# A change to a kernel

A Trainium2 kernel in Tile for eight cores. Each change is traced through the code before it is run; then its result is given, and at the end why.

## The inputs

From the reference program:

~~~python
kernel_name = 'mk_prb_d1_jaxref_r8_92d24f'
~~~

The reference program's inputs, by name, type and shape, before any split over the cores:

~~~text
L0_attn_x: bfloat16 [2, 1024, 128]
L0_attn_in_proj_w: bfloat16 [4, 384, 128]
L0_attn_in_proj_b: bfloat16 [4, 384]
L0_attn_out_proj_w: bfloat16 [4, 128, 128]
L0_attn_out_proj_b: bfloat16 [4, 128]
L0_attn_ffn1_w: bfloat16 [4, 512, 128]
L0_attn_ffn1_b: bfloat16 [4, 512]
L0_attn_ffn2_w: bfloat16 [4, 128, 512]
L0_attn_ffn2_b: bfloat16 [4, 128]
L0_attn_ln1_w: bfloat16 [4, 128]
L0_attn_ln1_b: bfloat16 [4, 128]
L0_attn_ln2_w: bfloat16 [4, 128]
L0_attn_ln2_b: bfloat16 [4, 128]
L0_attn_final_w: bfloat16 [128]
L0_attn_final_b: bfloat16 [128]
L0_ffn_router_w: bfloat16 [128, 8]
L0_ffn_router_b: bfloat16 [8]
L0_ffn_w1: bfloat16 [8, 128, 512]
L0_ffn_b1: bfloat16 [8, 512]
L0_ffn_w2: bfloat16 [8, 512, 128]
L0_ffn_b2: bfloat16 [8, 128]
~~~

## The kernel

This version passes the check below. Lines that stand in the diff are not repeated here, as marked.

~~~python
import math
import concourse.bass as bass
import concourse.tile as tile
from concourse import mybir
BF = mybir.dt.bfloat16
F32 = mybir.dt.float32
I32 = mybir.dt.int32
U32 = mybir.dt.uint32
ALU = mybir.AluOpType
ACT = mybir.ActivationFunctionType
# ... lines 11 to 16 stand in the diff
SLOTS = [(0,), (1,), (2,), (3,), (4,), (5, 6, 7)]
EXPERTS = {0: [0, 1], 1: [2, 3], 2: [4, 5], 3: [6, 7]}
def nq(kb):
    return 128 - 16 * kb
def input_shard_spec():
    return {}
def kernel(tc, ins, outs):
    nc = tc.nc
    out = outs[0]
    g = {k[3:]: v for k, v in ins.items()}
    with (
        tc.sbuf_pool(name="const", bufs=1) as cp,
        tc.sbuf_pool(name="recv", bufs=1) as rp,
        tc.sbuf_pool(name="work", bufs=2) as wp,
        tc.psum_pool(name="ps_s", bufs=2) as ps_s,
        tc.psum_pool(name="ps_o", bufs=2) as ps_o,
        tc.psum_pool(name="ps_m", bufs=2) as ps_m,
        tc.manual_schedule(engines={ET.Activation, ET.PE, ET.Pool}),
    ):
        def misc(dt=F32, name="misc"):
            return ps_m.tile([128, 2048 // (4 if dt == F32 else 2)], dt, name=name, tag="misc")
        def edge(b, dt, name):
            if b == 1:
                return misc(dt, name)
            return ps_o.tile([128, 2048 // (4 if dt == F32 else 2)], dt, name=name, tag="o")
        pid_sp = nc.sync.partition_id()
        pid_v = nc.vector.partition_id()
        xin = cp.tile([128, NB, 128], BF, name="xin")
        for b in range(NB):
            src = g["attn_x"][b].rearrange("(k c j) d -> c k j d", k=8, c=8, j=16)
            nc.sync.dma_start(out=xin[:, b], in_=src[bass.ds(pid_sp, 1)])
        wi_n = cp.tile([128, L, 3, 128], BF, name="wi_n")
        nc.scalar.dma_start(out=wi_n[:, 0], in_=g["attn_in_proj_w"][0].rearrange("(c o) d -> o c d", c=3))
        vec_n = cp.tile([8, 128], BF, name="vec_n")
        nc.scalar.dma_start(out=vec_n[0:4, :], in_=g["attn_ln1_w"][:, :])
        nc.scalar.dma_start(out=vec_n[4:8, :], in_=g["attn_ln1_b"][:, :])
        pb_n = cp.tile([4, 384], BF, name="pb_n")
        nc.scalar.dma_start(out=pb_n[:], in_=g["attn_in_proj_b"][:, :])
        wo_n = cp.tile([128, L, 128], BF, name="wo_n")
        nc.sync.dma_start(out=wo_n[:], in_=g["attn_out_proj_w"][:, :, :].rearrange("l o i -> o l i"))
        vec2_n = cp.tile([56, 128], BF, name="vec2_n")
        nc.sync.dma_start(out=vec2_n[0:16, :], in_=g["attn_ffn1_b"].rearrange("l (c f) -> (l c) f", c=4))
        nc.sync.dma_start(out=vec2_n[16:48, :], in_=g["ffn_b1"].rearrange("e (c f) -> (e c) f", c=4))
        nc.sync.dma_start(out=vec2_n[48:52, :], in_=g["attn_ln2_w"][:, :])
        nc.sync.dma_start(out=vec2_n[52:56, :], in_=g["attn_ln2_b"][:, :])
        w1_n = cp.tile([128, L, 4, 128], BF, name="w1_n")
        w2_n = cp.tile([128, L, 512], BF, name="w2_n")
        nc.sync.dma_start(out=w1_n[:, 0], in_=g["attn_ffn1_w"][0].rearrange("(c f) d -> f c d", c=4))
        nc.sync.dma_start(out=w2_n[:, 0], in_=g["attn_ffn2_w"][0])
        bo_bc = cp.tile([128, L, 128], BF, name="bo_bc")
        nc.sync.dma_start(out=bo_bc[:], in_=g["attn_out_proj_b"][:, :].partition_broadcast(128))
        rw = cp.tile([128, NE], BF, name="rw")
        nc.sync.dma_start(out=rw[:], in_=g["ffn_router_w"][:, :])
        rb = cp.tile([128, NE], BF, name="rb")
        nc.sync.dma_start(out=rb[:], in_=g["ffn_router_b"][:].partition_broadcast(128))
        b2_bc = cp.tile([128, L, 128], BF, name="b2_bc")
        nc.sync.dma_start(out=b2_bc[:], in_=g["attn_ffn2_b"][:, :].partition_broadcast(128))
        mb2 = cp.tile([NE, 128], BF, name="mb2")
        nc.sync.dma_start(out=mb2[:], in_=g["ffn_b2"][:, :])
        fb = cp.tile([128, 128], BF, name="fb")
        nc.sync.dma_start(out=fb[:], in_=g["attn_final_b"][:].partition_broadcast(128))
        w1e = cp.tile([128, NE, 512], BF, name="w1e")
        w2e = cp.tile([128, NE, 4, 128], BF, name="w2e")
        def load_experts(es):
            for e in es:
                nc.sync.dma_start(out=w1e[:, e], in_=g["ffn_w1"][e])
                nc.sync.dma_start(out=w2e[:, e], in_=g["ffn_w2"][e].rearrange("(c f) d -> f c d", c=4))
        def load_layer(l):
            nc.sync.dma_start(out=wi_n[:, l], in_=g["attn_in_proj_w"][l].rearrange("(c o) d -> o c d", c=3))
            nc.sync.dma_start(out=w1_n[:, l], in_=g["attn_ffn1_w"][l].rearrange("(c f) d -> f c d", c=4))
            nc.sync.dma_start(out=w2_n[:, l], in_=g["attn_ffn2_w"][l])
        load_experts([0, 1])
        load_layer(1)
        load_experts([2, 3])
        load_layer(2)
        load_layer(3)
        load_experts([4, 5, 6, 7])
        fw = cp.tile([128, 128], BF, name="fw")
        nc.sync.dma_start(out=fw[:], in_=g["attn_final_w"][:].partition_broadcast(128))
        neg_half = cp.tile([128, 4], F32, name="neg_half")
        nc.gpsimd.memset(neg_half[:], -0.5)
        ident = cp.tile([128, 128], BF, name="ident")
        nc.gpsimd.memset(ident[:], 1.0)
        nc.gpsimd.affine_select(out=ident[:], in_=ident[:], compare_op=ALU.is_equal, fill=0.0,
                                base=0, pattern=[[-1, 128]], channel_multiplier=1)
# ... lines 102 to 109 stand in the diff
                       allow_small_or_imprecise_dtypes=True)
# ... lines 111 to 120 stand in the diff
            mv = wp.tile([128, 2], F32, name=f"mv{tagp}", tag=f"mv{tagp}")
            nc.vector.bn_aggr(mv[:], st[:])
            return mv
        def ln_apply(x, mv, out_t, tagp):
            ve = wp.tile([128, 1], F32, name=f"ve{tagp}", tag=f"ve{tagp}")
            nc.vector.tensor_scalar(ve[:], mv[:, 1:2], EPS, None, ALU.add)
            rs = wp.tile([128, 1], F32, name=f"rs{tagp}", tag=f"rs{tagp}")
            nc.gpsimd.tensor_tensor(rs[:], ve[:], neg_half[:, 0:1], ALU.pow)
# ... lines 129 to 136 stand in the diff
        bob = cp.tile([128, L, 128], F32, name="bob")
        wiU = cp.tile([128, L, 384], BF, name="wiU")
        wiT = cp.tile([128, L, 384], BF, name="wiT")
        woT = cp.tile([128, L, 128], BF, name="woT")
# ... lines 141 to 155 stand in the diff
            nc.vector.tensor_copy(vec2T[:], p[:, 0:56])
            nc.vector.tensor_copy(vec2B[:], p[:, 52:56])
        def prep_in(l):
            p = misc(BF, "wip")
            for c in range(3):
# ... lines 161 to 176 stand in the diff
            nc.tensor.transpose(p[:, 0:128], wo_n[:, l], ident[:])
            nc.vector.tensor_copy(woT[:, l], p[:, 0:128])
        def prep_ob(l):
            p = misc(F32, "wob")
            nc.tensor.matmul(p[:, 0:128], bv[:, l], woT[:, l], start=True, stop=True)
            nc.vector.tensor_add(bob[:, l], p[:, 0:128], bo_bc[:, l])
        def prep_w1(l):
            p = misc(BF, "w1p")
            for c in range(4):
                nc.tensor.transpose(p[:, 128 * c:128 * c + 128], w1_n[:, l, c], ident[:])
            nc.vector.tensor_copy(w1U[:, l], p[:, 0:512])
            nc.vector.tensor_scalar(w1T[:, l], w1U[:, l], vec2T[:, 48 + l:49 + l], None, ALU.mult)
        def prep_w1b(l):
            p = misc(F32, "w1b")
            for c in range(4):
                nc.tensor.matmul(p[:, c:c + 1], w1U[:, l, 128 * c:128 * c + 128], vec2B[:, l:l + 1],
                                 start=True, stop=True)
            nc.vector.tensor_add(b1T[:, l], p[:, 0:4], vec2T[:, 4 * l:4 * l + 4])
        def prep_w2(l):
            p = misc(BF, "w2p")
# ... lines 197 to 214 stand in the diff
                    ln(xres[b][:], xh[:], f"a{b}")
                    yield
                p = edge(b, BF, "xhTp")
                nc.tensor.transpose(p[:, 0:128], xh[:], ident[:])
                xT = wp.tile([128, 128], BF, name=f"xT{b}", tag=f"xT{b}")
# ... lines 220 to 245 stand in the diff
                xb = wp.tile([128, 128], F32, name=f"xb{b}", tag=f"xb{b}")
                nc.gpsimd.tensor_add(xb[:], xres[b][:], bob[:, l])
                xresb[b] = xb
# ... lines 249 to 255 stand in the diff
                    n = nq(kb)
# ... lines 257 to 263 stand in the diff
            def expo(b, kbs, gp):
                s = sbuf_s.pop((b, kbs, gp))
                off = 0
                for kb in kbs:
                    n = nq(kb)
                    pt = P[kb]
                    nc.scalar.activation(
# ... lines 271 to 283 stand in the diff
                for kb in kbs:
                    for h in range(8 * gp, 8 * gp + 8):
                        nc.tensor.matmul(o[:, VW * h:VW * h + VW], P[kb][:, h, :],
                                         vr[l][b][:, 144 * kb + 9 * h:144 * kb + 9 * h + VW],
# ... lines 288 to 297 stand in the diff
                nc.tensor.transpose(p[:, 0:128], at[:].rearrange("p h d -> p (h d)"), ident[:])
                aT = wp.tile([128, 128], BF, name=f"aT{b}", tag=f"aT{b}")
                nc.vector.tensor_copy(aT[:], p[:, 0:128])
                yield
                p = misc(F32, "yp")
                nc.tensor.matmul(p[:, 0:128], aT[:], woT[:, l], start=True, stop=True)
                x1 = wp.tile([128, 128], F32, name=f"x1{b}", tag=f"x1{b}")
                nc.vector.tensor_add(x1[:], p[:, 0:128], xresb[b][:])
                xh = wp.tile([128, 128], BF, name=f"yh{b}", tag=f"yh{b}")
                mv = ln_stats(x1[:], f"b{b}")
                yield
                ln_apply(x1[:], mv, xh[:], f"b{b}")
                yield
                p = misc(BF, "yhTp")
                nc.tensor.transpose(p[:, 0:128], xh[:], ident[:])
                xT = wp.tile([128, 128], BF, name=f"yT{b}", tag=f"yT{b}")
                nc.vector.tensor_copy(xT[:], p[:, 0:128])
                yield
                hp = misc(F32, "hp")
                for c in range(4):
                    nc.tensor.matmul(hp[:, 128 * c:128 * c + 128], w1T[:, l, 128 * c:128 * c + 128], xT[:],
                                     start=True, stop=True)
                x1b = wp.tile([128, 128], F32, name=f"x1b{b}", tag=f"x1b{b}")
                nc.gpsimd.tensor_add(x1b[:], x1[:], b2_bc[:, l])
                res[b] = (x1b, hp)
                yield
            def post2(l, b, x1, hp):
                gT = wp.tile([128, 512], BF, name=f"gT{b}", tag=f"gT{b}")
                for c in range(4):
                    nc.scalar.activation(gT[:, 128 * c:128 * c + 128], hp[:, 128 * c:128 * c + 128], ACT.Gelu,
                                         bias=b1T[:, l, c:c + 1])
                yield
                p = edge(b, F32, "fp")
                for c in range(4):
                    nc.tensor.matmul(p[:, 0:128], gT[:, 128 * c:128 * c + 128], w2T[:, l, c],
                                     start=(c == 0), stop=(c == 3))
                x2 = wp.tile([128, 128], F32, name=f"x2{b}", tag=f"x2{b}")
                nc.vector.tensor_add(x2[:], p[:, 0:128], x1[:])
                xres[b] = x2
                if l + 1 < L:
                    yield from qkv_send(l + 1, b)
                    bias_res(l + 1, b)
                else:
                    yield from final(b)
            def final(b):
                mv = ln_stats(xres[b][:], f"f{b}")
                xc = wp.tile([128, 128], F32, name=f"xc{b}", tag=f"xc{b}")
                ve = wp.tile([128, 1], F32, name=f"vef{b}", tag=f"vef{b}")
                nc.vector.tensor_scalar(ve[:], mv[:, 1:2], EPS, None, ALU.add)
                rs = wp.tile([128, 1], F32, name=f"rsf{b}", tag=f"rsf{b}")
                nc.gpsimd.tensor_tensor(rs[:], ve[:], neg_half[:, 0:1], ALU.pow)
                nc.vector.scalar_tensor_tensor(xc[:], xres[b][:], mv[:, 0:1], fw[:], ALU.subtract, ALU.mult)
                yield
                xs = wp.tile([128, 128], BF, name=f"xs{b}", tag=f"xs{b}")
                nc.vector.scalar_tensor_tensor(xs[:], xc[:], rs[:], acc[b][:], ALU.mult, ALU.add)
                sem = cc.sems[2 * L * NB + b]
                cc.remote_dma_broadcast_einops(fin[b][:], xs[:], remote_sem=sem,
                                               repeat="R (k j) f -> S (k R) j f", sizes={"k": 8})
                cc.wait_inc(sem, 16, acquire=[fin[b][:]])
                dst = out[b].rearrange("(p j) d -> p j d", j=16)
                nc.sync.dma_start(out=dst, in_=fin[b][:])
                yield
            xn = [cp.tile([128, 128], F32, name=f"xn{b}") for b in range(NB)]
            acc = [cp.tile([128, 128], F32, name=f"acc{b}") for b in range(NB)]
            xnT = cp.tile([128, NB, 128], BF, name="xnT")
            xnTf = cp.tile([128, NB, 128], F32, name="xnTf")
            gates = [cp.tile([128, NE], F32, name=f"gate{b}") for b in range(NB)]
            startup = tc.manual_schedule(engines={ET.DVE})
# ... lines 366 to 389 stand in the diff
            vv = cp.tile([128, 2, NB], F32, name="vv")
            for b in range(NB):
                st = wp.tile([128, 6], F32, name="st0", tag="st0")
                nc.vector.bn_stats(st[:], xin[:, b])
                nc.vector.bn_aggr(mvs[:, b], st[:])
            nc.vector.tensor_scalar(vv[:, 0], mvs[:, :, 1], 1.0 + EPS, EPS * EPS, ALU.mult, ALU.add)
            nc.vector.tensor_scalar(vv[:, 1], mvs[:, :, 1], EPS, None, ALU.add)
            rss = cp.tile([128, 2, NB], F32, name="rss")
# ... lines 398 to 404 stand in the diff
                nc.gpsimd.memset(P[kb][:, :, 0:16 * kb], 0.0)
# ... lines 406 to 415 stand in the diff
                                        ALU.subtract, ALU.mult)
            qkv0 = [qkv_send(0, b, xh0[b]) for b in range(NB)]
            for _ in range(2):
                for q in qkv0:
                    next(q)
            for b in range(NB):
# ... lines 422 to 429 stand in the diff
                nc.tensor.transpose(p[:, 0:128], xn[b][:], identf[:])
                nc.vector.tensor_copy(xnTf[:, b], p[:, 0:128])
                nc.gpsimd.tensor_copy(xnT[:, b], xnTf[:, b])
                p = misc(F32, "logit")
# ... lines 434 to 447 stand in the diff
                nc.vector.tensor_scalar(ee[:, 2:3], ee[:, 1:2], 1.0, None, ALU.add)
                g2 = wp.tile([128, 2], F32, name="g2", tag="g2")
                nc.vector.reciprocal(g2[:, 0:1], ee[:, 2:3])
                nc.vector.tensor_mul(g2[:, 1:2], g2[:, 0:1], ee[:, 1:2])
                ga = wp.tile([128, NE], F32, name="ga", tag="ga")
                nc.vector.tensor_scalar(ga[:], hrow[:, 0:NE], ixf[:, 0:1], g2[:, 0:1], ALU.is_equal, ALU.mult)
                gb = wp.tile([128, NE], F32, name="gb", tag="gb")
                nc.vector.tensor_scalar(gb[:], hrow[:, 0:NE], ixf[:, 1:2], g2[:, 1:2], ALU.is_equal, ALU.mult)
                nc.vector.tensor_add(gates[b][:], ga[:], gb[:])
                gbf = wp.tile([128, NE], BF, name="gbf", tag="gbf")
                nc.vector.tensor_copy(gbf[:], gates[b][:])
                p = misc(BF, "gTp")
                nc.tensor.transpose(p[0:NE, 0:128], gbf[:], ident[:])
                gTs = wp.tile([NE, 128], BF, name="gTs", tag="gTs")
                nc.vector.tensor_copy(gTs[:], p[0:NE, 0:128])
                return gTs
            def router3(b, gTs):
                xfb = wp.tile([128, 128], F32, name="xfb", tag="xfb")
                nc.gpsimd.tensor_add(xfb[:], xin[:, b], fb[:])
                p = misc(F32, "gb2")
                nc.tensor.matmul(p[:, 0:128], gTs[:], mb2[:], start=True, stop=True)
                nc.vector.tensor_add(acc[b][:], p[:, 0:128], xfb[:])
            identf = cp.tile([128, 128], F32, name="identf")
            nc.gpsimd.tensor_copy(identf[:], ident[:])
            rwf = cp.tile([128, NE], F32, name="rwf")
            nc.gpsimd.tensor_copy(rwf[:], rw[:])
            def expert1(e):
                hp = ps_s.tile([128, 2, 512], F32, name="mh", tag="s")
                for c in range(4):
                    o = hp[:, c // 2, 256 * (c % 2):256 * (c % 2) + 256]
                    nc.tensor.matmul(o, w1e[:, e, 128 * c:128 * c + 128], xnT[:].rearrange("p a b -> p (a b)"),
                                     start=True, stop=True)
                return hp
            def expert2(e, hp):
                gt = wp.tile([128, 4, NB, 128], BF, name="gt", tag="gt")
                for c in range(4):
                    nc.scalar.activation(gt[:, c].rearrange("p b t -> p (b t)"),
                                         hp[:, c // 2, 256 * (c % 2):256 * (c % 2) + 256], ACT.Gelu,
                                         bias=vec2T[:, 16 + 4 * e + c:17 + 4 * e + c])
                return gt
            def expert3(e, gt):
                p = misc(F32, "mo")
                for b in range(NB):
                    o = p[:, 128 * b:128 * b + 128]
                    for c in range(4):
                        nc.tensor.matmul(o, gt[:, c, b], w2e[:, e, c], start=(c == 0), stop=(c == 3))
                for b in range(NB):
                    nc.vector.scalar_tensor_tensor(acc[b][:], p[:, 128 * b:128 * b + 128], gates[b][:, e:e + 1],
                                                   acc[b][:], ALU.mult, ALU.add)
            rt = {}
            side = {}
            def at_slot(l, i, f):
# ... lines 500 to 505 stand in the diff
                at_slot(0, 9 + b, lambda b=b: rt.__setitem__(b, router2(b, *rt[b])))
                at_slot(0, 11 + b, lambda b=b: router3(b, rt[b]))
            for l in range(L - 1):
                for f, i in zip([prep_in, prep_inb, prep_o, prep_ob, prep_w1, prep_w1b, prep_w2],
                                [14, 15, 16, 17, 19, 20, 21] if l == 0 else [5, 7, 8, 8, 9, 10, 11]):
                    at_slot(l, i, lambda f=f, l=l: f(l + 1))
            units = [(b, kbs, gp) for b in range(NB) for kbs in SLOTS for gp in range(2)]
            LAG = 2
            NU = len(units)
            late = None
            gts = []
            for l in range(L):
                es = EXPERTS[l]
                o = [ps_o.tile([128, 512], F32, name="o", tag="o") for _ in range(NB)]
                res = [None, None]
                for i in range(2):
                    scores(l, *units[i])
                p0 = None
                for i in range(NU):
                    b, kbs, gp = units[i]
                    expo(b, kbs, gp)
                    if i + 2 < NU:
                        scores(l, *units[i + 2])
                    if late is not None and i in (0, 1, 2, 3):
                        next(late, None)
                    if gts and i in (4, 6):
                        expert3(*gts.pop(0))
                    if i >= LAG:
                        av(l, *units[i - LAG], o[units[i - LAG][0]])
                    for f in side.get((l, i), []):
                        f()
                    if i == 11 + LAG:
                        p0 = post1(l, 0, o[0], res)
                    if p0 is not None and i in (13, 14, 15, 17, 18, 20):
                        next(p0)
                c0 = post2(l, 0, *res[0])
                next(c0)
                for i in range(NU - LAG, NU):
                    av(l, *units[i], o[units[i][0]])
                hps = [expert1(es[0])]
                p1 = post1(l, 1, o[1], res)
                next(p1)
                gts = [(es[0], expert2(es[0], hps[0]))]
                next(p1)
                next(c0)
                next(p1)
                hps.append(expert1(es[1]))
                gts.append((es[1], expert2(es[1], hps[1])))
                next(p1)
                if l + 1 < L:
                    next(c0)
                next(p1)
                if l + 1 < L:
                    next(c0)
                next(p1, None)
                late = post2(l, 1, *res[1])
                next(late)
                if l + 1 == L:
                    while gts:
                        expert3(*gts.pop(0))
                    next(c0)
                next(late)
                next(c0, None)
            for _ in late:
                pass
~~~

## The check

Each version is built for the chip and then run in the instruction-level simulator with its race detector on. The run must end, and the outputs must be finite and agree with the reference within bounds. A version can fail by a data race, a semaphore race, a deadlock, NaN or inf, wrong values, a read of memory that it has not written, or a refusal by the build. The simulator fills memory that was never written with NaN and refuses most reads of bytes that still belong to an earlier tile. Tile gives a tile its slot at its first write; tiles of one tag take their slots in the order in which the code first writes them, while other ready work may be reordered; a deadlock over slots is found when the kernel is built.

## Change 1, to the kernel above

~~~diff
--- before.py
+++ after.py
@@ -11,6 +11,7 @@
 ET = mybir.EngineType
 L, D, H, F, T, NB, NE = 4, 128, 16, 512, 1024, 2, 8
 EPS = 1e-5
+QS = 1.0 / math.sqrt(8.0)
 SLOPES = [2.0 ** (-0.5 * (h + 1)) for h in range(H)]
 GROUPS = [list(range(8))]
 VW = 32
@@ -102,8 +103,11 @@
         ctab = cp.tile([128, 8], F32, name="ctab")
         nc.gpsimd.iota(ctab[:], pattern=[[16, 8]], base=0, channel_multiplier=0,
                        allow_small_or_imprecise_dtypes=True)
-        dist = cp.tile([128, 8, 16], F32, name="dist")
-        nc.gpsimd.iota(dist[:], pattern=[[128, 8], [1, 16]], base=0, channel_multiplier=-1,
+        dist = cp.tile([128, 16], F32, name="dist")
+        nc.gpsimd.iota(dist[:], pattern=[[1, 16]], base=0, channel_multiplier=-1,
+                       allow_small_or_imprecise_dtypes=True)
+        qpos = cp.tile([128, 8, 16], F32, name="qpos")
+        nc.gpsimd.iota(qpos[:], pattern=[[128, 8], [1, 16]], base=0, channel_multiplier=0,
                        allow_small_or_imprecise_dtypes=True)
         hrow = cp.tile([128, 16], F32, name="hrow")
         nc.gpsimd.iota(hrow[:], pattern=[[1, 16]], base=0, channel_multiplier=0,
@@ -111,10 +115,16 @@
         pi = cp.tile([128, 1], I32, name="pi")
         nc.gpsimd.iota(pi[:], pattern=[[0, 1]], base=0, channel_multiplier=1)
         slopes = cp.tile([128, H], F32, name="slopes")
-        floc = cp.tile([128, 16], F32, name="floc")
-        nc.gpsimd.memset(floc[:, 0:8], 1.0)
-        for h in range(8, H):
+        for h in range(2):
             nc.gpsimd.memset(slopes[:, h:h + 1], SLOPES[h])
+        for n in (2, 4, 8):
+            nc.gpsimd.tensor_scalar(slopes[:, n:2 * n], slopes[:, 0:n], 2.0 ** (-n / 2), None, ALU.mult)
+        krow = cp.tile([128, 8, 16, 8], F32, name="krow")
+        nc.gpsimd.iota(krow[64:128], pattern=[[16, 8], [1, 16], [0, 8]], base=0, channel_multiplier=0,
+                       allow_small_or_imprecise_dtypes=True)
+        kblk = cp.tile([128, 8, 16, 8], F32, name="kblk")
+        nc.gpsimd.iota(kblk[64:128], pattern=[[0, 8], [0, 16], [128, 8]], base=0, channel_multiplier=0,
+                       allow_small_or_imprecise_dtypes=True)
         def ln_stats(x, tagp):
             st = wp.tile([128, 6], F32, name=f"st{tagp}", tag=f"st{tagp}")
             nc.vector.bn_stats(st[:], x)
@@ -129,8 +139,8 @@
             nc.vector.tensor_scalar(out_t, x, mv[:, 0:1], rs[:], ALU.subtract, ALU.mult)
         def ln(x, out_t, tagp):
             ln_apply(x, ln_stats(x, tagp), out_t, tagp)
-        vecT = cp.tile([128, 16], F32, name="vecT")
-        vecB = cp.tile([128, 16], BF, name="vecB")
+        vecT = cp.tile([128, 20], F32, name="vecT")
+        vecB = cp.tile([128, 8], BF, name="vecB")
         vec2T = cp.tile([128, 56], F32, name="vec2T")
         vec2B = cp.tile([128, 4], BF, name="vec2B")
         b1T = cp.tile([128, L, 4], F32, name="b1T")
@@ -141,15 +151,19 @@
         w1U = cp.tile([128, L, 512], BF, name="w1U")
         w1T = cp.tile([128, L, 512], BF, name="w1T")
         w2T = cp.tile([128, L, 4, 128], BF, name="w2T")
-        bq = cp.tile([128, L], F32, name="bq")
+        bq = cp.tile([64, L, 2], F32, name="bq")
+        lnq = cp.tile([128, L], F32, name="lnq")
         bv = cp.tile([128, L, 128], BF, name="bv")
         def prep_vec():
             p = misc(BF, "vecp")
             nc.tensor.transpose(p[:, 0:8], vec_n[:, :], ident[0:8, 0:8])
-            nc.tensor.transpose(p[:, 8:12], pb_n[:, 0:128], ident[0:4, 0:4])
-            nc.tensor.transpose(p[:, 12:16], pb_n[:, 256:384], ident[0:4, 0:4])
-            nc.vector.tensor_copy(vecT[:], p[:, 0:16])
-            nc.vector.tensor_copy(vecB[:], p[:, 0:16])
+            nc.tensor.transpose(p[:, 8:12], pb_n[:, 256:384], ident[0:4, 0:4])
+            for gp in range(2):
+                nc.tensor.transpose(p[0:64, 12 + 4 * gp:16 + 4 * gp], pb_n[:, 64 * gp:64 * gp + 64], ident[0:4, 0:4])
+            nc.vector.tensor_copy(vecT[:, 0:12], p[:, 0:12])
+            nc.vector.tensor_copy(vecB[:], p[:, 0:8])
+            nc.vector.tensor_scalar(lnq[:], vecT[:, 0:4], QS, None, ALU.mult)
+            nc.vector.tensor_copy(vecT[0:64, 12:20], p[0:64, 12:20])
         def prep_vec2():
             p = misc(BF, "vec2p")
             nc.tensor.transpose(p[:, 0:56], vec2_n[:, :], ident[0:56, 0:56])
@@ -161,16 +175,22 @@
                 nc.tensor.transpose(p[:, 128 * c:128 * c + 128], wi_n[:, l, c], ident[:])
             if l == 0:
                 nc.scalar.copy(wiU[:, l], p[:, 0:384])
-                nc.vector.tensor_scalar(wiT[:, l], p[:, 0:384], vecT[:, l:l + 1], None, ALU.mult)
+                nc.vector.tensor_scalar(wiT[:, l, 128:384], p[:, 128:384], vecT[:, l:l + 1], None, ALU.mult)
+                nc.vector.tensor_scalar(wiT[:, l, 0:128], p[:, 0:128], lnq[:, l:l + 1], None, ALU.mult)
             else:
                 nc.vector.tensor_copy(wiU[:, l], p[:, 0:384])
-                nc.vector.tensor_scalar(wiT[:, l], wiU[:, l], vecT[:, l:l + 1], None, ALU.mult)
+                nc.vector.tensor_scalar(wiT[:, l, 128:384], wiU[:, l, 128:384], vecT[:, l:l + 1], None, ALU.mult)
+                nc.vector.tensor_scalar(wiT[:, l, 0:128], wiU[:, l, 0:128], lnq[:, l:l + 1], None, ALU.mult)
         def prep_inb(l):
             p2 = misc(F32, "wib")
-            nc.tensor.matmul(p2[:, 0:1], wiU[:, l, 0:128], vecB[:, 4 + l:5 + l], start=True, stop=True)
-            nc.tensor.matmul(p2[:, 1:2], wiU[:, l, 256:384], vecB[:, 4 + l:5 + l], start=True, stop=True)
-            nc.vector.tensor_add(bq[:, l:l + 1], p2[:, 0:1], vecT[:, 8 + l:9 + l])
-            nc.vector.tensor_scalar(bv[:, l], vecT[:, 12 + l:13 + l].to_broadcast([128, 128]), p2[:, 1:2], None,
+            nc.tensor.matmul(p2[:, 0:1], wiU[:, l, 256:384], vecB[:, 4 + l:5 + l], start=True, stop=True)
+            for gp in range(2):
+                nc.tensor.matmul(p2[0:64, 1 + gp:2 + gp], wiU[:, l, 64 * gp:64 * gp + 64], vecB[:, 4 + l:5 + l],
+                                 start=True, stop=True)
+            for gp in range(2):
+                nc.vector.tensor_scalar(bq[:, l, gp:gp + 1], p2[0:64, 1 + gp:2 + gp],
+                                        vecT[0:64, 12 + 4 * gp + l:13 + 4 * gp + l], QS, ALU.add, ALU.mult)
+            nc.vector.tensor_scalar(bv[:, l], vecT[:, 8 + l:9 + l].to_broadcast([128, 128]), p2[:, 0:1], None,
                                     ALU.add)
         def prep_o(l):
             p = misc(BF, "wop")
@@ -197,18 +217,19 @@
             for c in range(4):
                 nc.tensor.transpose(p[:, 128 * c:128 * c + 128], w2_n[:, l, 128 * c:128 * c + 128], ident[:])
             nc.vector.tensor_copy(w2T[:, l].rearrange("p a b -> p (a b)"), p[:, 0:512])
-        kr = [[rp.tile([128, 1024], BF, name=f"kr{l}{b}") for b in range(NB)] for l in range(L)]
+        kr = [[rp.tile([128, 2048], BF, name=f"kr{l}{b}") for b in range(NB)] for l in range(L)]
         vr = [[rp.tile([128, 8 * 144 + VW], BF, name=f"vr{l}{b}") for b in range(NB)] for l in range(L)]
         vs = [rp.tile([128, 16, 9], BF, name=f"vs{b}") for b in range(NB)]
         fin = [rp.tile([64, 16, 128], BF, name=f"fin{b}") for b in range(NB)]
         P = [rp.tile([128, 16, 128], BF, name=f"P{kb}") for kb in range(8)]
-        shared = [t[:] for r in kr for t in r] + [t[:, 0:1152] for r in vr for t in r] + [t[:] for t in fin]
+        shared = [t[0:64] for r in kr for t in r] + [t[:, 0:1152] for r in vr for t in r] + [t[:] for t in fin]
         with tc.collective(replica_groups=GROUPS, shared_outs=shared, sems=2 * L * NB + NB) as cc:
             xres = [None, None]
             qexp = [None, None]
             xresb = [None, None]
             qes = [rp.tile([128, 16, 128], BF, name=f"qe{b}") for b in range(NB)]
-            m16 = cp.tile([128, 16, 128], BF, name="m16")
+            m8 = cp.tile([64, 8, 128], BF, name="m8")
+            rec_all = rp.tile([128, L * NB, 16], F32, name="rec_all")
             def qkv_send(l, b, xh=None):
                 if xh is None:
                     xh = wp.tile([128, 128], BF, name=f"xh{b}", tag=f"xh{b}")
@@ -220,26 +241,30 @@
                 nc.vector.tensor_copy(xT[:], p[:, 0:128])
                 yield
                 p = misc(F32, "qkv")
-                nc.tensor.matmul(p[:, 0:128], wiT[:, l, 128:256], xT[:], start=True, stop=True)
-                nc.tensor.matmul(p[:, 128:256], xT[:], wiT[:, l, 256:384], start=True, stop=True)
-                nc.tensor.matmul(p[:, 256:384], wiT[:, l, 0:128], xT[:], start=True, stop=True)
-                kT = wp.tile([128, 128], BF, name=f"kT{b}", tag=f"kT{b}")
-                nc.vector.tensor_copy(kT[:].rearrange("p (j k) -> p k j", k=8),
-                                      p[:, 0:128].rearrange("p (k j) -> p k j", k=8))
+                for gp in range(2):
+                    nc.tensor.matmul(p[0:64, 128 * gp:128 * gp + 128], wiT[:, l, 128 + 64 * gp:192 + 64 * gp], xT[:],
+                                     start=True, stop=True)
+                nc.tensor.matmul(p[:, 256:384], xT[:], wiT[:, l, 256:384], start=True, stop=True)
+                kT = wp.tile([64, 256], BF, name=f"kT{b}", tag=f"kT{b}")
+                nc.vector.tensor_copy(kT[:].rearrange("p (j g k) -> p g k j", g=2, k=8),
+                                      p[0:64, 0:256].rearrange("p (g k j) -> p g k j", g=2, k=8))
                 ks, vsem = cc.sems[2 * (NB * l + b)], cc.sems[2 * (NB * l + b) + 1]
-                cc.remote_dma_broadcast_einops(kr[l][b][:].rearrange("p (r f) -> p r f", r=8), kT[:],
+                cc.remote_dma_broadcast_einops(kr[l][b][0:64].rearrange("p (r f) -> p r f", r=8), kT[:],
                                                remote_sem=ks, repeat="R p f -> S p R f")
-                nc.vector.tensor_tensor(vs[b][:, :, 0:8],
-                                        p[:, 128:256].rearrange("p (h d) -> p h d", h=16),
-                                        floc[:].unsqueeze(2).to_broadcast([128, 16, 8]), ALU.mult)
+                p2 = edge(b, F32, "qp")
+                for gp in range(2):
+                    nc.tensor.matmul(p2[0:64, 128 * gp:128 * gp + 128], wiT[:, l, 64 * gp:64 * gp + 64], xT[:],
+                                     start=True, stop=True)
+                nc.vector.tensor_copy(vs[b][:, :, 0:8], p[:, 256:384].rearrange("p (h d) -> p h d", h=16))
                 cc.remote_dma_broadcast_einops(vr[l][b][:, 0:1152].rearrange("p (k f) -> p k f", k=8), vs[b][:].rearrange("p h d -> p (h d)"),
                                                remote_sem=vsem, repeat="R (k j) f -> S (R j) k f", sizes={"k": 8})
-                qT = wp.tile([128, 128], BF, name=f"qT{b}", tag=f"qT{b}")
-                nc.vector.tensor_scalar(qT[:], p[:, 256:384], bq[:, l:l + 1], 1.0 / math.sqrt(8.0), ALU.add, ALU.mult)
+                qT = wp.tile([64, 2, 128], BF, name=f"qT{b}", tag=f"qT{b}")
                 qe = qes[b]
+                nc.vector.tensor_tensor(qT[:], p2[0:64, 0:256].rearrange("p (g q) -> p g q", g=2),
+                                        bq[:, l].unsqueeze(2).to_broadcast([64, 2, 128]), ALU.add)
                 for gp in range(2):
-                    nc.vector.tensor_tensor(qe[:, 8 * gp:8 * gp + 8], m16[:, 8 * gp:8 * gp + 8],
-                                            qT[:].unsqueeze(1).to_broadcast([128, 8, 128]), ALU.mult)
+                    nc.vector.tensor_tensor(qe[0:64, 8 * gp:8 * gp + 8], m8[:],
+                                            qT[:, gp].unsqueeze(1).to_broadcast([64, 8, 128]), ALU.mult)
                 qexp[b] = qe
                 yield
             def bias_res(l, b):
@@ -249,7 +274,7 @@
             sbuf_s = {}
             def scores(l, b, kbs, gp):
                 if kbs[0] == 0 and gp == 0:
-                    cc.wait_inc(cc.sems[2 * (NB * l + b)], 16, acquire=[kr[l][b][:]])
+                    cc.wait_inc(cc.sems[2 * (NB * l + b)], 16, acquire=[kr[l][b][0:64]])
                 s = ps_s.tile([128, 2, 512], F32, name="s", tag="s")
                 off = 0
                 for kb in kbs:
@@ -257,7 +282,7 @@
                     for gi in range(2):
                         i = 2 * gp + gi
                         nc.tensor.matmul(s[:, gi, off:off + 4 * n].rearrange("p (h q) -> p h q", h=4),
-                                         kr[l][b][:, kb::8], qexp[b][:, 4 * i:4 * i + 4, 16 * kb:128],
+                                         kr[l][b][:, 8 * gp + kb::16], qexp[b][:, 4 * i:4 * i + 4, 16 * kb:128],
                                          start=True, stop=True)
                     off += 4 * n
                 sbuf_s[(b, kbs, gp)] = s
@@ -271,13 +296,9 @@
                         pt[:, 8 * gp:8 * gp + 8, 16 * kb:128].rearrange("p (g h) q -> p g h q", g=2),
                         s[:, :, off:off + 4 * n].rearrange("p g (h q) -> p g h q", h=4), ACT.Exp)
                     off += 4 * n
-                    if gp == 0:
-                        nc.vector.tensor_tensor(pt[:, 0:8, 16 * kb:128], pt[:, 0:8, 16 * kb:128],
-                                                etab[:, :, 0:n], ALU.mult)
-                    else:
-                        nc.gpsimd.tensor_tensor(pt[:, 8:16, 16 * kb:16 * kb + 16],
-                                                pt[:, 8:16, 16 * kb:16 * kb + 16],
-                                                cmask[:].unsqueeze(1).to_broadcast([128, 8, 16]), ALU.mult)
+                    nc.vector.tensor_tensor(pt[:, 8 * gp:8 * gp + 8, 16 * kb:16 * kb + 16],
+                                            pt[:, 8 * gp:8 * gp + 8, 16 * kb:16 * kb + 16],
+                                            cmask[:].unsqueeze(1).to_broadcast([128, 8, 16]), ALU.min)
             def av(l, b, kbs, gp, o):
                 if kbs[0] == 0 and gp == 0:
                     cc.wait_inc(cc.sems[2 * (NB * l + b) + 1], 16, acquire=[vr[l][b][:, 0:1152]])
@@ -288,10 +309,10 @@
                                          start=(kb == 0 and h == 0), stop=(kb == 7), skip_group_check=True)
             def post1(l, b, o, res):
                 ov = o[:, 0:16 * VW].rearrange("p (h d) -> p h d", d=VW)
-                rec = wp.tile([128, 16], F32, name=f"rec{b}", tag=f"rec{b}")
-                nc.vector.reciprocal(rec[:], ov[:, :, 8])
+                rec = rec_all[:, NB * l + b]
+                nc.vector.reciprocal(rec, ov[:, :, 8])
                 at = wp.tile([128, 16, 8], BF, name=f"at{b}", tag=f"at{b}")
-                nc.vector.tensor_tensor(at[:], ov[:, :, 0:8], rec[:].unsqueeze(2).to_broadcast([128, 16, 8]),
+                nc.vector.tensor_tensor(at[:], ov[:, :, 0:8], rec.unsqueeze(2).to_broadcast([128, 16, 8]),
                                         ALU.mult)
                 yield
                 p = misc(BF, "aTp")
@@ -366,24 +387,45 @@
             startup.__enter__()
             c16 = cp.tile([128, 1], F32, name="c16")
             nc.vector.tensor_copy(c16[:], ctab[:, bass.ds(pid_v, 1)])
-            pf = cp.tile([128, 4], F32, name="pf")
-            pj = cp.tile([128, 2], I32, name="pj")
-            nc.vector.tensor_single_scalar(pj[:, 0:1], pi[:], 4, ALU.arith_shift_right)
-            nc.vector.tensor_single_scalar(pj[:, 1:2], pi[:], 3, ALU.arith_shift_right)
-            nc.vector.tensor_copy(pf[:, 3:4], pi[:])
-            nc.vector.tensor_copy(pf[:, 0:2], pj[:])
-            distc = cp.tile([128, 128], F32, name="distc")
-            nc.vector.tensor_scalar(distc[:], dist[:].rearrange("p a b -> p (a b)"), c16[:], 0.0, ALU.add, ALU.max)
-            tl = cp.tile([128, 1], F32, name="tl")
-            nc.vector.tensor_scalar(tl[:], pf[:, 0:1], 112.0, -512.0, ALU.mult, ALU.add)
-            nc.vector.tensor_scalar(tl[:], tl[:], pf[:, 3:4], c16[:], ALU.add, ALU.add)
-            flarg = cp.tile([128, 8], F32, name="flarg")
-            nc.vector.tensor_scalar(flarg[:], slopes[:, 8:16], tl[:], None, ALU.mult)
-            nc.scalar.activation(floc[:, 8:16], flarg[:], ACT.Exp)
-            m16s = cp.tile([128, 16], F32, name="m16s")
-            nc.vector.tensor_scalar(m16s[:], hrow[:], pf[:, 1:2], None, ALU.is_equal)
+            pf = cp.tile([128, 2], F32, name="pf")
+            pj = cp.tile([128, 1], I32, name="pj")
+            nc.vector.tensor_single_scalar(pj[:], pi[:], 3, ALU.arith_shift_right)
+            nc.vector.tensor_copy(pf[:, 0:1], pj[:])
+            nc.vector.tensor_copy(pf[:, 1:2], pi[:])
+            m8s = cp.tile([64, 8], F32, name="m8s")
+            nc.vector.tensor_scalar(m8s[:], hrow[0:64, 0:8], pf[0:64, 0:1], None, ALU.is_equal)
             cmask = cp.tile([128, 16], BF, name="cmask")
-            nc.vector.tensor_scalar(cmask[:], dist[:, 0, :], c16[:], 0.0, ALU.add, ALU.is_ge)
+            nc.vector.tensor_scalar(cmask[:], dist[:], c16[:], 0.0, ALU.add, ALU.is_ge)
+            nc.vector.tensor_scalar(cmask[:], cmask[:], 3e38, None, ALU.mult)
+            sel = cp.tile([128, 8], F32, name="sel")
+            for i in range(5):
+                nc.vector.tensor_scalar(sel[:, i:i + 1], pf[:, 1:2], 64.0 + i, None, ALU.is_equal)
+            nc.vector.tensor_add(sel[:, 5:6], sel[:, 0:1], sel[:, 1:2])
+            nc.vector.tensor_add(sel[:, 6:7], sel[:, 2:3], sel[:, 3:4])
+            nc.vector.tensor_scalar(qpos[:], qpos[:], c16[:], None, ALU.add)
+            shi = cp.tile([128, H], BF, name="shi")
+            nc.vector.tensor_copy(shi[:], slopes[:])
+            smid = cp.tile([128, H], F32, name="smid")
+            nc.vector.tensor_sub(smid[:], slopes[:], shi[:])
+            selq = cp.tile([128, 3], F32, name="selq")
+            nc.vector.tensor_add(selq[:, 0:1], sel[:, 0:1], sel[:, 2:3])
+            nc.vector.tensor_add(selq[:, 1:2], sel[:, 1:2], sel[:, 3:4])
+            nc.vector.tensor_scalar(selq[:, 2:3], sel[:, 4:5], -1.0, None, ALU.mult)
+            taux = cp.tile([128, H], F32, name="taux")
+            nc.vector.tensor_scalar(taux[:], shi[:], selq[:, 0:1], None, ALU.mult)
+            nc.vector.scalar_tensor_tensor(taux[:], smid[:], selq[:, 1:2], taux[:], ALU.mult, ALU.add)
+            waux = cp.tile([128, H], F32, name="waux")
+            nc.vector.tensor_scalar(waux[:], slopes[:], selq[:, 2:3], None, ALU.mult)
+            for h in range(H):
+                nc.scalar.activation(qes[0][64:128, h], qpos[64:128].rearrange("p a b -> p (a b)"), ACT.Identity,
+                                     scale=waux[64:128, h:h + 1], bias=taux[64:128, h:h + 1])
+            ka = krow[64:128].rearrange("p a b c -> p (a b c)")
+            kb_ = kblk[64:128].rearrange("p a b c -> p (a b c)")
+            nc.vector.tensor_scalar(ka, ka, sel[64:128, 5:6], sel[64:128, 4:5], ALU.mult, ALU.add)
+            for gp in range(2):
+                nc.vector.scalar_tensor_tensor(kr[0][0][64:128].rearrange("p (x g k) -> p x g k", g=2, k=8)[:, :, gp], kb_.rearrange("p (x k) -> p x k", k=8), sel[64:128, 6:7], ka.rearrange("p (x k) -> p x k", k=8), ALU.mult, ALU.add)
+            nc.vector.tensor_copy(kr[0][1][64:128], kr[0][0][64:128])
+            nc.vector.tensor_copy(qes[1][64:128], qes[0][64:128])
             for kb in range(1, 5):
                 nc.gpsimd.memset(P[kb][:, :, 0:16 * kb], 0.0)
             mvs = cp.tile([128, NB, 2], F32, name="mvs")
@@ -398,7 +440,7 @@
             for i in range(2):
                 nc.gpsimd.tensor_tensor(rss[:, i], vv[:, i], neg_half[:, 0:2], ALU.pow)
             for b in range(NB):
-                nc.gpsimd.tensor_copy(vs[b][:, :, 8], floc[:])
+                nc.gpsimd.memset(vs[b][:, :, 8], 1.0)
             for t in [t for r in vr for t in r]:
                 nc.gpsimd.memset(t[:, 1152:1152 + VW], 0.0)
             for kb in range(5, 8):
@@ -406,10 +448,7 @@
             prep_vec()
             prep_in(0)
             prep_inb(0)
-            nc.scalar.copy(m16[:], m16s[:].unsqueeze(2).to_broadcast([128, 16, 128]))
-            etab = cp.tile([128, 8, 128], BF, name="etab")
-            for h in range(8):
-                nc.scalar.activation(etab[:, h], distc[:], ACT.Exp, scale=-SLOPES[h])
+            nc.scalar.copy(m8[:], m8s[:].unsqueeze(2).to_broadcast([64, 8, 128]))
             xh0 = [cp.tile([128, 128], BF, name=f"xh0{b}") for b in range(NB)]
             for b in range(NB):
                 nc.vector.tensor_scalar(xh0[b][:], xin[:, b], mvs[:, b, 0:1], rss[:, 0, b:b + 1],
@@ -422,8 +461,6 @@
                 nc.gpsimd.tensor_scalar(xn[b][:], xin[:, b], mvs[:, b, 0:1], rss[:, 1, b:b + 1],
                                         ALU.subtract, ALU.mult)
                 xres[b] = xn[b]
-            nc.vector.tensor_tensor(etab[:, :, 0:16], etab[:, :, 0:16],
-                                    cmask[:].unsqueeze(1).to_broadcast([128, 8, 16]), ALU.mult)
             startup.__exit__(None, None, None)
             def router(b):
                 p = misc(F32, "xnTp")
@@ -434,14 +471,14 @@
                 nc.tensor.matmul(p[:, 0:NE], xnTf[:, b], rwf[:], start=True, stop=True)
                 lg = wp.tile([128, NE], F32, name="lg", tag="lg")
                 nc.vector.tensor_add(lg[:], p[:, 0:NE], rb[:])
-                m8 = wp.tile([128, 8], F32, name="m8", tag="m8")
-                nc.vector.max(out=m8[:], in_=lg[:])
+                mx = wp.tile([128, 8], F32, name="mx", tag="mx")
+                nc.vector.max(out=mx[:], in_=lg[:])
                 ix = wp.tile([128, 8], U32, name="ix", tag="ix")
-                nc.vector.max_index(out=ix[:], in_max=m8[:], in_values=lg[:])
+                nc.vector.max_index(out=ix[:], in_max=mx[:], in_values=lg[:])
                 ixf = wp.tile([128, 2], F32, name="ixf", tag="ixf")
                 nc.vector.tensor_copy(ixf[:], ix[:, 0:2])
                 ee = wp.tile([128, 4], F32, name="ee", tag="ee")
-                nc.vector.tensor_sub(ee[:, 0:1], m8[:, 1:2], m8[:, 0:1])
+                nc.vector.tensor_sub(ee[:, 0:1], mx[:, 1:2], mx[:, 0:1])
                 return ixf, ee
             def router2(b, ixf, ee):
                 nc.scalar.activation(ee[:, 1:2], ee[:, 0:1], ACT.Exp)
@@ -500,6 +537,9 @@
                 side.setdefault((l, i), []).append(f)
             for i, f in [(2, prep_o), (3, prep_ob), (4, lambda l: prep_vec2()), (5, prep_w1), (7, prep_w1b), (8, prep_w2)]:
                 at_slot(0, i, lambda f=f: f(0))
+            for l in range(1, L):
+                for b in range(NB):
+                    at_slot(0, 2 * l + b, lambda l=l, b=b: nc.vector.tensor_copy(kr[l][b][64:128], kr[0][0][64:128]))
             for b in range(NB):
                 at_slot(0, 4 + 2 * b, lambda b=b: rt.__setitem__(b, router(b)))
                 at_slot(0, 8, lambda b=b: bias_res(0, b))
~~~

### Trace

1. Hunks in order.
- `QS` constant.
- `dist` shrinks to [128,16]; `qpos` [128,8,16] is new.
- `floc` goes; `slopes` is built by doubling; `krow`, `kblk` are iotas on partitions 64:128.
- `vecT` 20 columns, `vecB` 8; `bq` [64,L,2]; `lnq`; `prep_vec`, `prep_in`, `prep_inb` re-laid.
- `kr` doubles to 2048 columns, shared only on 0:64; `m16` becomes `m8`; `rec_all` replaces tag `rec{b}`.
- `qkv_send`: K and Q come in two 64-row halves; Q uses a second PSUM tile from `edge`; `vs` loses its factor.
- `scores` strides by 16; `expo` applies a `min` on the diagonal only.
- Startup fills auxiliary rows of `qes` and `kr`; `etab` goes; router `m8` becomes `mx`; `at_slot` copies auxiliary rows for layers 1..3.

2. Slopes. Heads 0 and 1 are memset to 2^-0.5 and 2^-1. For n=2, columns 2:4 get columns 0:2 times 2^-1; n=4 multiplies by 2^-2; n=8 by 2^-4. Column h+n equals `SLOPES[h]`·2^(-n/2), so all 16 are right. Each Q7 core reads only its own partitions' earlier output, so the Pool warning about other cores' partitions does not bite.

3. Are K columns consistent? `kT` is `(j g k)`, so the received column is 256r+16j+8g+k. The read `kr[l][b][:, 8 * gp + kb::16]` takes column 16x+8gp+kb with x=16r+j: 128 columns; first start 0, last start 15, ending at 2047. The key at output partition x is position 128kb+16r+j. `vr` uses `(R j)` on partitions, the same x. Queries are local 16k+j at position 128k+16c+j, which `qpos` plus `c16` reproduces. The indices agree.

4. Auxiliary rows, by hand. `sel` columns 0..4 mark partitions 64..68.
- K: `ka*sel5+sel4` gives krow (16a+b, 0..127) on rows 64 and 65, 1 on row 68, 0 elsewhere; `kb_*sel6+ka` puts 128c (0..896) on rows 66 and 67. All are exact in bf16. The (x k) flattening matches x=16a+b.
- Q: `taux` is shi on 64 and 66, smid on 65 and 67; `waux` is -slope on 68. Other rows are 0·qpos+0.
- Product: (shi+smid)(k) − slope·q.

Question: does bf16 rounding of slope·q, near 723 with an error up to 2, spoil results? Row 68 of K is 1 for every key, so the error is the same for all keys of one query and head, and the division by column 8 removes it. The slope split leaves about 2^-17 relative, under 0.01 in the exponent. Values hold.

5. The old factor in `vs` and column 8 is gone: column 8 is memset to 1.0 and the V copy is plain. The full bias now sits in the scores, so numerator and denominator agree. Off-diagonal query blocks lie after every key of block kb, so only the 16 diagonal columns need masking; columns below 16kb keep their zero memsets.

6. Can Exp overflow? On core 0, query 0, key 127, head 0: 0.707·127 is about 90, above fp32's 88.7, so P takes +inf there. `cmask` is 0 for these and 3e38 (finite in bf16) otherwise. `ALU.min` gives min(inf,0)=0, where a multiply would have given NaN. Both gp halves are clipped before `av` reads them. Unmasked exponents have k≤q, so they stay small; the self key keeps the denominator near order one. Infinity lives only between ACT and DVE and never enters a matmul. Whether a transient inf counts is left as a small risk.

7. Never-written bytes. `scores` reads all 128 rows of `kr` and `qexp`. `kr[0][0][64:128]` is written by the two `scalar_tensor_tensor` calls (gp 0 and 1), and `kr[0][1]`, `qes[1]` by copies; `qes[0][64:128]` by 16 Identity activations. Layers 1..3 get theirs at slots (0,2)..(0,7), written in the code before `scores(1, ...)`. `sel` column 7, `vecT[64:128,12:20]` and `krow[0:64]` are unwritten, but every read of `sel` is of `sel[...,0:7]`, every read of `vecT` columns 12:20 is of `vecT[0:64,...]`, and every read of `krow` is of `[64:128]`. The old names `floc`, `etab`, `m16` and `distc` have no reader left in the diff.

8. Q scaling. `lnq` carries QS into `wiT[:, l, 0:128]`; `bq` is (W·lnb + bias)·QS; the sum is the scaled query. Bias columns: transposes of `pb_n[:, 64gp:...]` land in 12+4gp, read at 12+4gp+l. V bias is now in 8..11, read at 8+l. `m8s` compares partition>>3 with 0..7 over 64 rows: one head per eight rows. Right.

9. Operands. `qT` takes one PSUM input plus SBUF `bq`; `bq` has PSUM in0 and an SBUF scalar. The two-input auxiliary operations all start at partition 64, so the Trainium skill's VectorE rule on different quadrants is met. Transposes write 4 bf16 columns from even offsets, in whole words. The QKV and Q matmuls each open and close their own columns, so clearing written bits harms no open group.

10. Slots: does `p2 = edge(b, F32, "qp")` deadlock? For b=1 it holds both `misc` slots with `qkv`. Startup order: xhTp1, qkv0, qkv1, qp1. qp1 waits for qkv0's readers, `kT` and `vs` of b=0, which precede it on DVE. Later, the predecessor's readers also precede it and none needs qp. For b=0 tag `o` runs o[0], o[1], fp, xhTp, qp; `c0` reaches fp after `post1(l,1)`'s first step has read o[1]. The next layer's `o` tiles come after qp. No cycle.

11. Races. Remote K writes touch 0:64 only, with `shared` and `acquire` narrowed alike; local auxiliary writes touch 64:128. Semaphores and the count 16 are unchanged. `qes` rows 64:128 are never rewritten. Startup: ACT's Identities need DVE's `taux`, and DVE's `qes[1]` copy needs ACT; nothing on ACT before them needs that copy.

12. Space in bytes per partition, rounded to 32. Const: about 72,928 (including krow and kblk 8,192, experts 16,384). Recv: kr 32,768, vr 18,944, vs 576, fin 8,192, P 32,768, qes 8,192, rec_all 512, giving 101,952. Work: 6,784·4 + 3,136·2 = 33,408. Total 208,288 against about 212,800 (about 208 KiB): it fits, by about 4,500.

13. No fault was met. The riskiest new access is the full-height read of `kr` in `scores`, closed by the startup writes and `at_slot(0, 2 * l + b, ...)`. Residual risks are the space margin and the transient infinity, closed by `ALU.min`. The forecast is a pass.

Verdict before the run: it passes the check (chance of passing: 82 in 100).

### Result

The version produced NaN or inf.

~~~text
concourse.bass_interp.WorkerFailure: Worker process crashed during simulation: 1 (exit code 1)
Worker 1 raised bass_rust.NonfiniteError: dt.float32@s_428_set:[[1024, 128], [1, 1024]]_acted has 21 nonfinite elements, 0.016021728515625%
~~~

## Trying a fix

Step 6 named this transient infinity. Worker 1 reports 21 nonfinite float32 values, likely in the `_acted` Exp result of tile `s`, before `ALU.min` can clip. A common shift of -40 in row 68 lowers every exponent and cancels in the division.

~~~diff
--- before.py
+++ after.py
@@ -408,10 +408,11 @@
             smid = cp.tile([128, H], F32, name="smid")
             nc.vector.tensor_sub(smid[:], slopes[:], shi[:])
-            selq = cp.tile([128, 3], F32, name="selq")
+            selq = cp.tile([128, 4], F32, name="selq")
             nc.vector.tensor_add(selq[:, 0:1], sel[:, 0:1], sel[:, 2:3])
             nc.vector.tensor_add(selq[:, 1:2], sel[:, 1:2], sel[:, 3:4])
             nc.vector.tensor_scalar(selq[:, 2:3], sel[:, 4:5], -1.0, None, ALU.mult)
+            nc.vector.tensor_scalar(selq[:, 3:4], sel[:, 4:5], -40.0, None, ALU.mult)
             taux = cp.tile([128, H], F32, name="taux")
-            nc.vector.tensor_scalar(taux[:], shi[:], selq[:, 0:1], None, ALU.mult)
+            nc.vector.tensor_scalar(taux[:], shi[:], selq[:, 0:1], selq[:, 3:4], ALU.mult, ALU.add)
             nc.vector.scalar_tensor_tensor(taux[:], smid[:], selq[:, 1:2], taux[:], ALU.mult, ALU.add)
             waux = cp.tile([128, H], F32, name="waux")
~~~

The largest bias falls from about 90 to 50, so a raw score needs about 37 to overflow even with rounding of row 68. The self key keeps the denominator near exp(-40), well inside fp32 and bf16; rounding of the shifted row is common to all keys. `selq` stays within its 32-byte padding. Remaining risks are very negative self scores and a fault hidden behind this early stop. Chance of passing: 84 in 100.

The patched version passed the check.

The pass bears out that the overflow was the only fault this check met. The patch cures it: `-40.0` cancels in the division, and the change stays whole at the price of one more small DVE instruction. The room is finite: a masked raw score above about 37 could still overflow at the largest distances. The pass shows only that no exponent overflowed on the check's inputs. The patched version was not run on a chip.

## Why change 1 failed

The deciding rule is the checker's, read off the message: a nonfinite activation result stops the run, whatever a later instruction makes of it. Before the change Exp saw q·k alone, and the distance factors came from `etab`, built from distances clamped at 0, and from `floc`.

On a chip only the checker objects: `min` with 0 removes each masked infinity before `av` reads P.

The trace in hindsight. Step 6 found the place and then closed it: "Infinity lives only between ACT and DVE and never enters a matmul." It had the arithmetic, but rested on no matmul reading the infinity and left "Whether a transient inf counts" as "a small risk". The check lists "NaN or inf" as a failure without limiting it to the outputs, and the message settles the question: it counts.

The evidence was all printed: `ACT.Exp` precedes `ALU.min`, and 3e38 in `cmask` with `min` in place of a multiply is needed only where infinities are expected. Step 6 counted a single pair. With `c16` = 0, bias alone passes the limit at distances 126 and 127, three pairs in head 0 of a diagonal block, and q·k can add others. Where `c16` is 16 the largest masked distance is 111 and the exact bias reaches only about 78.5, so q·k has to supply the rest there. The message does not say which core's `c16` worker 1 had.

Step 13 is therefore false in saying "No fault was met" and that the risk is "closed by `ALU.min`". Step 9's "all start at partition 64" is too wide: the operations that build `sel`, `smid`, `selq` and `taux` start at partition 0, but the inputs of each agree, so its conclusion stands. The space estimate of step 12 was no obstacle: both versions were built and simulated.

To carry over. When a change folds a positional bias into attention scores and leaves the causal mask until after Exp, compute the largest masked exponent against about 88.7: an overflow fails this check at the activation even if a later `min` erases it.
